# A change to a kernel

A Trainium2 kernel in Tile for eight cores. Each change is traced through the code before it is run; then its result is given, and at the end why.

## The inputs

From the reference program:

~~~python
kernel_name = 'mk_audio_tower_d1_tok_audfeat768_r4_e9f6dd'
~~~

The reference program's inputs, by name, type and shape, before any split over the cores:

~~~text
x: bfloat16 [8, 1024, 192]
L0_tok_w: bfloat16 [192, 1]
L0_tok_b: bfloat16 [1]
L0_attn_Wq: bfloat16 [4, 192, 192]
L0_attn_bq: bfloat16 [4, 192]
L0_attn_Wk: bfloat16 [4, 192, 192]
L0_attn_bk: bfloat16 [4, 192]
L0_attn_Wv: bfloat16 [4, 192, 192]
L0_attn_bv: bfloat16 [4, 192]
L0_attn_Wc: bfloat16 [4, 192, 192]
L0_attn_bc: bfloat16 [4, 192]
L0_attn_Wo: bfloat16 [4, 192, 192]
L0_attn_bo: bfloat16 [4, 192]
L0_attn_g1: bfloat16 [4, 192]
L0_attn_b1: bfloat16 [4, 192]
L0_attn_Wi: bfloat16 [4, 192, 768]
L0_attn_bi: bfloat16 [4, 768]
L0_attn_Wo2: bfloat16 [4, 768, 192]
L0_attn_bo2: bfloat16 [4, 192]
L0_attn_g2: bfloat16 [4, 192]
L0_attn_b2: bfloat16 [4, 192]
L0_ffn_enc_w: bfloat16 [192, 64]
L0_ffn_enc_b: bfloat16 [64]
L0_ffn_sw_w: bfloat16 [64, 8]
L0_ffn_sw_b: bfloat16 [8]
L0_ffn_w1: bfloat16 [8, 192, 64]
L0_ffn_b1: bfloat16 [8, 64]
L0_ffn_w2: bfloat16 [8, 64, 192]
L0_ffn_b2: bfloat16 [8, 192]
~~~

## The kernel

This version passes the check below.

~~~python
import math
from concourse import bass, mybir
import concourse.tile as tile
F32 = mybir.dt.float32
BF = mybir.dt.bfloat16
HF = mybir.dt.float16
I32 = mybir.dt.int32
AF = mybir.ActivationFunctionType
ALU = mybir.AluOpType
AX = mybir.AxisListType
L, H, D, DH, F = 4, 12, 192, 16, 768
NTOK, S = 1024, 717
NB = 6
HW = (384, 333)
QS = 384
ROWS = (128, 128, 128, 128, 128, 77)
SHIFT = 32.0
HP = 6
WV = 3
NG = 3
def input_shard_spec():
    return {"x": (("core_a", "core_b", "hbm"), None, None)}
class K:
    def __init__(self, tc, ins, outs):
        self.tc, self.nc, self.ins, self.outs = tc, tc.nc, ins, outs
    def mm(self, out, lhsT, rhs, start, stop):
        self.nc.tensor.matmul(out, lhsT=lhsT, rhs=rhs, start=start, stop=stop)
    def tr_(self, out, in_, ident):
        self.nc.tensor.transpose(out, in_, ident)
    def st(self, shape, dt, name):
        return self.cp.tile(shape, dt, name=name)
    def t_bank(self):
        self.nt += 1
        return self.T if self.nt % 2 or not self.two else self.acc_bank
    def tr_bank(self, dt):
        return self.t_bank().bitcast(dt)
    def slot(self):
        self.nslot += 1
        return self.S[self.nslot % 3]
    def nat(self, f):
        if self.two:
            ts = [self.t_bank(), self.t_bank()]
            ys = [ts[lb // 2][:, (lb % 2) * D:(lb % 2 + 1) * D] for lb in range(3)]
            for lb in range(3):
                f(lb, ys[lb])
                if lb < 2:
                    yield
            return ys
        y = self.wp.tile([128, 3, D], F32, name="ynat", bufs=1)
        for lbs in ((0, 1), (2,)):
            t = self.t_bank()
            for i, lb in enumerate(lbs):
                f(lb, t[:, i * D:i * D + D])
                if i < len(lbs) - 1:
                    yield
            self.nc.vector.tensor_copy(y[:, lbs[0]:lbs[-1] + 1].rearrange("p a d -> p (a d)"), t[:, 0:len(lbs) * D])
            if lbs[0] == 0:
                yield
        return [y[:, lb] for lb in range(3)]
    def dma(self, out, in_):
        if self.early:
            self.ndma += 1
            self.nc.sync.dma_start(out=out, in_=in_)
        else:
            self.nc.gpsimd.dma_start(out=out, in_=in_)
    def weight_tiles(self):
        w = {}
        for nm, shape in (("WA", [128, 2, D]), ("WB", [128, 2, D]), ("SA", [128, 2, D]), ("SB", [128, 2, D]),
                          ("PA", [128, 2, 3, 128]), ("PB", [128, 2, 3, 128]), ("WoA", [128, D]), ("WoB", [128, D]), ("RBo", [128, D]),
                          ("RBo2", [128, D]), ("WiA", [128, F]), ("WiB", [128, F]), ("W2", [128, 6, D])):
            w[nm] = self.st(shape, BF, "w" + nm)
        z = self.nc.gpsimd
        for nm in ("WB", "SB", "WoB", "RBo", "RBo2", "WiB"):
            z.memset(w[nm][0:64], 0.0)
        for nm in ("PA", "PB"):
            z.memset(w[nm][:], 0.0)
        for m, v in ((0, -4.0 * SHIFT), (1, 1.0)):
            z.memset(w["PB"][0:1, m].rearrange("p g (a d) -> p (g a) d", a=4)[:, :, 16:17], v)
        for nm in ("RBo", "RBo2"):
            z.memset(w[nm][64:128, 0:128], 0.0)
            self.nc.gpsimd.tensor_copy(w[nm][64:128, 128:192], self.idf[64:128, 64:128])
        self.w = w
    def load_proj(self, l):
        ins, dma, w = self.ins, self.dma, self.w
        for tA, tB, names in (("SA", "SB", "qk"), ("WA", "WB", "cv")):
            for m, nm in enumerate(names):
                a = ins["L0_attn_W" + nm]
                dma(w[tA][:, m], a[l, 0:128, :])
                dma(w[tB][64:128, m], a[l, 128:192, :])
                dma(w[tB][0:1, m], ins["L0_attn_b" + nm][l:l + 1, :])
        for src, dst in ((w["SA"], w["PA"]), (w["SB"], w["PB"])):
            for m in range(2):
                self.nc.gpsimd.tensor_copy(dst[:, m].rearrange("p g (a d) -> p (g a) d", a=4)[:, :, 0:DH],
                                           src[:, m].rearrange("p (h d) -> p h d", d=DH))
    def load_ffn(self, l):
        ins, dma, w = self.ins, self.dma, self.w
        dma(w["WoA"][:], ins["L0_attn_Wo"][l, 0:128, :])
        dma(w["WoB"][64:128], ins["L0_attn_Wo"][l, 128:192, :])
        dma(w["RBo"][0:1], ins["L0_attn_bo"][l:l + 1, :])
        dma(w["WiA"][:], ins["L0_attn_Wi"][l, 0:128, :])
        dma(w["WiB"][64:128], ins["L0_attn_Wi"][l, 128:192, :])
        dma(w["RBo2"][0:1], ins["L0_attn_bo2"][l:l + 1, :])
        dma(w["W2"][:], ins["L0_attn_Wo2"][l].rearrange("(k p) n -> p k n", p=128))
    def load(self):
        nc, ins = self.nc, self.ins
        st = self.st
        self.early, self.ndma = True, 0
        ab = [self.E1AB[i // 2][:].rearrange("p r h c -> p (r h c)")[:, (i % 2) * 2304:(i % 2) * 2304 + 2304] for i in range(6)]
        gg = [t[:].rearrange("p h c -> p (h c)") for t in self.G]
        self.x_sb = ab[0].bitcast(BF)[:, 0:8 * D].rearrange("p (j d) -> p j d", j=8)
        self.oh = [ab[1 + j // 3].bitcast(BF)[:, (j % 3) * 768:(j % 3 + 1) * 768] for j in range(8)]
        self.sB = ab[4][:, 0:2048].bitcast(F32)
        self.sS = ab[5][:, 0:2048].bitcast(F32)
        self.jk = [gg[0][:, 0:1024], gg[1][:, 0:1024], gg[2][:, 0:1024], gg[3][:, 0:1024]]
        self.m2 = gg[0][:, 1024:2048].rearrange("p (a b) -> p a b", a=8)
        self.iota = gg[1].bitcast(HF)[:, 1024:1792]
        self.w_b = gg[2][:, 1024:1024 + D]
        xv = ins["x"][0].rearrange("(p j) d -> p j d", j=8)
        nc.sync.dma_start(out=self.x_sb[:, 0:4], in_=xv[:, 0:4])
        nc.scalar.dma_start(out=self.w_b, in_=ins["L0_tok_w"][:, 0].partition_broadcast(128))
        nc.sync.dma_start(out=self.x_sb[:, 4:8], in_=xv[:, 4:8])
        self.tokb = st([128, 1], BF, "tokb")
        nc.scalar.dma_start(out=self.tokb[:], in_=ins["L0_tok_b"][:].partition_broadcast(128))
        self.idf = st([128, 128], F32, "idf")
        nc.gpsimd.memset(self.idf[:], 0.0)
        nc.gpsimd.affine_select(out=self.idf[:], in_=self.idf[:], pattern=[[-1, 128]], compare_op=ALU.not_equal,
                                fill=1.0, base=0, channel_multiplier=1)
        self.idh = st([128, 128], HF, "idh")
        self.idb = st([128, 128], BF, "idb")
        nc.gpsimd.tensor_copy(self.idh[:], self.idf[:])
        nc.gpsimd.tensor_copy(self.idb[:], self.idf[:])
        nc.gpsimd.memset(self.m2, 0.5)
        nc.gpsimd.affine_select(out=self.m2, in_=self.m2, pattern=[[0, 8], [-1, 128]], compare_op=ALU.is_gt,
                                fill=-0.5, base=0, channel_multiplier=1)
        self.m8 = st([128, 8, 8], F32, "m8")
        nc.gpsimd.memset(self.m8[:], 1.0)
        nc.gpsimd.affine_select(out=self.m8[:], in_=self.m8[:], pattern=[[1, 8], [-1, 8]], compare_op=ALU.is_gt,
                                fill=0.0, base=0, channel_multiplier=0)
        for a, nb, base in ((0, 3, 0), (3, 2, 384), (5, 1, 640)):
            nc.gpsimd.iota(self.iota[:, a * 128:(a + nb) * 128], pattern=[[1, nb], [nb, 128]], base=base, channel_multiplier=0,
                           allow_small_or_imprecise_dtypes=True)
        self.negI = st([128, 128], BF, "negI")
        nc.gpsimd.tensor_scalar(self.negI[:], self.idf[:], -1.0, None, op0=ALU.mult)
        self.ones1 = st([128, 1], F32, "ones1")
        nc.gpsimd.memset(self.ones1[:], 1.0)
        self.mhalf = st([128, 3], F32, "mhalf")
        nc.gpsimd.memset(self.mhalf[:], -0.5)
        self.iota8 = st([128, 3, 8], F32, "iota8")
        nc.gpsimd.iota(self.iota8[:], pattern=[[0, 3], [1, 8]], base=0, channel_multiplier=0, allow_small_or_imprecise_dtypes=True)
    def load2(self):
        nc, ins, st = self.nc, self.ins, self.st
        dma = self.dma
        self.weight_tiles()
        self.load_proj(0)
        self.load_ffn(0)
        z = nc.gpsimd
        self.RX = st([128, D], BF, "RX")
        z.memset(self.RX[:], 0.0)
        z.tensor_copy(self.RX[64:128, 128:192], self.idf[64:128, 64:128])
        pv = st([64, 128], BF, "pvrows")
        pw = st([32, 128], BF, "pwrows")
        nc.gpsimd.memset(pv[:], 0.0)
        nc.gpsimd.memset(pw[:], 0.0)
        dma(pv[0:24, :], ins["L0_attn_bi"][:, :].rearrange("l (k p) -> (l k) p", p=128))
        for i, nm in enumerate(("g1", "b1", "g2", "b2")):
            a = ins["L0_attn_" + nm]
            dma(pv[24 + 4 * i:28 + 4 * i, :], a[:, 0:128])
            dma(pw[4 * i:4 * i + 4, 64:128], a[:, 128:192])
        dma(pv[40:44, :], ins["L0_ffn_b1"][:, :].rearrange("(c e) r -> c (e r)", e=2))
        dma(pw[16:17, 0:64], ins["L0_ffn_enc_b"][:].unsqueeze(0))
        self.pvrows, self.pwrows = pv, pw
        self.encA = st([128, 64], BF, "encA")
        self.encB = st([128, 64], BF, "encB")
        z.memset(self.encB[0:64], 0.0)
        dma(self.encA[:], ins["L0_ffn_enc_w"][0:128, :])
        dma(self.encB[64:128], ins["L0_ffn_enc_w"][128:192, :])
        self.sw = st([65, 8], BF, "sw")
        dma(self.sw[0:64, :], ins["L0_ffn_sw_w"][:, :])
        dma(self.sw[64:65, :], ins["L0_ffn_sw_b"][:].unsqueeze(0))
        self.w1A = st([128, 8, 64], BF, "w1A")
        self.w1B = st([128, 8, 64], BF, "w1B")
        z.memset(self.w1B[0:64], 0.0)
        w1 = ins["L0_ffn_w1"]
        dma(self.w1A[:], w1[:, 0:128, :].rearrange("e d r -> d e r"))
        dma(self.w1B[64:128], w1[:, 128:192, :].rearrange("e d r -> d e r"))
        self.w2 = st([128, 4, D], BF, "w2")
        dma(self.w2[:], ins["L0_ffn_w2"][:, :, :].rearrange("(c e) r d -> (e r) c d", e=2))
        self.b2 = st([8, D], BF, "b2")
        dma(self.b2[:], ins["L0_ffn_b2"][:, :])
        z = nc.gpsimd
        self.xT = [(st([128, QS], HF, f"xTA{h}"), st([128, QS], HF, f"xTB{h}")) for h in range(2)]
        self.aT = [(st([128, QS], HF, "aTA"), st([128, QS], HF, "aTB"))] * 2
        self.cxT = [(st([128, QS], HF, "cxTA"), st([128, QS], HF, "cxTB"))] * 2
        self.hT = [st([128, 6, QS], HF, "hT")] * 2
        for A, B in (self.xT[0], self.xT[1], self.aT[0]):
            z.memset(A[:, 320:], 0.0)
            z.memset(B[:], 0.0)
            z.memset(B[0:1, :], 1.0)
        z.memset(self.cxT[0][0][:, 320:], 0.0)
        z.memset(self.cxT[0][1][:], 0.0)
        k1, c1, v1 = st([128, 3, QS], HF, "kTB"), st([128, 3, QS], BF, "cTB"), st([128, 3, H + 2, 17], HF, "VB")
        self.kT = [[st([128, 3, QS], HF, f"kTA{p}"), k1] for p in range(2)]
        self.qT = [st([128, 3, QS], HF, f"qT{h}") for h in range(2)]
        z.memset(self.qT[1][:, :, 320:], 0.0)
        self.cT = [[st([128, 3, QS], BF, f"cTA{p}"), c1] for p in range(2)]
        self.V = [[st([128, 3, H + 2, 17], HF, f"VA{p}"), v1] for p in range(2)]
        for p in range(2):
            for h in range(2 - p):
                z.memset(self.V[p][h][:], 2.0)
                if h:
                    z.memset(self.kT[p][h][:, :, 320:], 0.0)
                    z.memset(self.cT[p][h][:, :, 320:], 0.0)
        self.cn = st([128, 3, H, 32], BF, "cn")
        z.memset(self.cn[:, :, :, 16:], 0.0)
        self.recs = st([128, L, 2, NG, 2, 12], F32, "recs")
        self.h_nat = st([128, NB, D], BF, "h_nat")
        self.out_nat = st([128, NB, D], BF, "out_nat")
    def e_tiles(self):
        st = lambda sh, dt, nm: self.ep.tile(sh, dt, name=nm)
        z = self.nc.gpsimd
        self.E2AA = [st([128, 4, 3 * QS], BF, f"E2AA{i}") for i in range(NG)]
        self.E1AA = [st([128, 4, 768], HF, f"E1AA{i}") for i in range(NG)]
        self.ETs = st([128, 6, 12, 128], HF, "ETs")
        self.ET = [self.ETs[:, i] for i in range(6)]
        every = self.ETs[:].rearrange("p a b c -> p (a b c)").bitcast(BF).rearrange("p (g r f) -> p g r f", g=2, r=8)
        self.every = [every[:, 0], every[:, 1]]
        self.E1AB = [st([128, 3, 4, QS], HF, f"E1AB{i}") for i in range(NG)]
        self.G = [st([128, 4, 3 * QS], BF, f"G{i}") for i in range(4)]
        self.E2X = [self.G[0], self.G[2]]
    def pad_cols(self):
        for t in self.E1AB:
            self.nc.gpsimd.memset(t[:, :, :, 332:], 1.0)
        for t in self.E2X:
            self.nc.gpsimd.memset(t[:, :, 998:], 1.0)
    def e1tba(self, i):
        return self.G[2 * i + 1][:].bitcast(HF).rearrange("p h (l k) -> p (h l) k", k=128)
    def free_tile(self, half):
        return self.G[2 * half + 1][:].rearrange("p h c -> p (h c)")
    def consts2(self):
        nc = self.nc
        self.sel = self.st([8, 512], BF, "sel")
        nc.gpsimd.memset(self.sel[:], 1.0)
        nc.gpsimd.affine_select(out=self.sel[:], in_=self.sel[:], pattern=[[1, 512]], compare_op=ALU.is_ge,
                                fill=0.0, base=0, channel_multiplier=-64)
        nc.gpsimd.affine_select(out=self.sel[:], in_=self.sel[:], pattern=[[-1, 512]], compare_op=ALU.is_ge,
                                fill=0.0, base=63, channel_multiplier=64)
        tr = self.tr_bank(BF)
        self.tr_(tr[:, 0:64], self.pvrows[:, :], self.idb[0:64, 0:64])
        self.tr_(tr[:, 64:96], self.pwrows[:, :], self.idb[0:32, 0:32])
        self.pc = self.st([128, 64], F32, "pc")
        self.pd = self.st([128, 32], F32, "pd")
        nc.vector.tensor_copy(self.pc[:], tr[:, 0:64])
        nc.vector.tensor_copy(self.pd[:], tr[:, 64:96])
    def select(self):
        nc, wp = self.nc, self.wp
        s = wp.tile([128, 8], F32, name="s", bufs=1)
        for j in range(8):
            nc.vector.scalar_tensor_tensor(self.jk[j % 4][:, 0:D], self.x_sb[:, j], 1.0, self.w_b, op0=ALU.mult, op1=ALU.mult,
                                           accum_out=s[:, j:j + 1])
        nc.vector.tensor_scalar(s[:], s[:], self.tokb[:], None, op0=ALU.add)
        sB = self.sB.rearrange("p (a b) -> p a b", a=8)
        nc.vector.tensor_copy(sB, s[:].unsqueeze(2).broadcast_to([128, 8, 128]))
        ns = wp.tile([128, 8], F32, name="ns", bufs=1)
        nc.vector.tensor_scalar(ns[:], s[:], -1.0, None, op0=ALU.mult)
        sr = self.slot()[:].rearrange("p a b -> p (a b)")
        for j in range(8):
            self.tr_(sr[:, j * 128:(j + 1) * 128], sB[:, j], self.idf[:])
        sS = self.sS
        nc.vector.tensor_copy(sS, sr)
        SS = wp.tile([128, 8], F32, name="SS", bufs=1)
        TC = wp.tile([128, 8], F32, name="TC", bufs=1)
        for j in range(8):
            nc.scalar.activation(self.jk[j % 2], sr, AF.Sign, bias=ns[:, j:j + 1], accum_out=SS[:, j:j + 1])
            nc.vector.scalar_tensor_tensor(self.jk[2 + j % 2], sS, s[:, j:j + 1], self.m2.rearrange("p a b -> p (a b)"),
                                           op0=ALU.is_equal, op1=ALU.mult, accum_out=TC[:, j:j + 1])
        eq = wp.tile([128, 8, 8], F32, name="eq", bufs=1)
        nc.vector.tensor_tensor(eq[:], s[:].unsqueeze(2).broadcast_to([128, 8, 8]),
                                s[:].unsqueeze(1).broadcast_to([128, 8, 8]), op=ALU.is_equal)
        nc.vector.tensor_tensor(eq[:], eq[:], self.m8[:], op=ALU.mult)
        cr = wp.tile([128, 8], F32, name="cr", bufs=1)
        nc.vector.tensor_reduce(cr[:], eq[:], axis=AX.X, op=ALU.add)
        nc.vector.tensor_tensor(TC[:], TC[:], cr[:], op=ALU.add)
        rank = wp.tile([128, 8], F32, name="rank", bufs=1)
        nc.vector.tensor_scalar(SS[:], SS[:], 0.5, 512.0, op0=ALU.mult, op1=ALU.add)
        nc.vector.tensor_tensor(rank[:], SS[:], TC[:], op=ALU.add)
        for half in range(2):
            for j in range(8):
                hs = slice(half * QS, half * QS + QS)
                nc.vector.tensor_scalar(self.oh[j][:, hs], self.iota[:, hs], rank[:, j:j + 1], None, op0=ALU.is_equal)
    def pick(self, half):
        nc = self.nc
        hn = self.h_nat[:, half * 3:half * 3 + 3]
        for lbs in ((0, 1), (2,)):
            t = self.t_bank()
            for i, lb in enumerate(lbs):
                b = half * 3 + lb
                for j in range(8):
                    self.mm(t[:, i * D:i * D + D], self.oh[j][:, b * 128:(b + 1) * 128], self.x_sb[:, j], j == 0, j == 7)
            nc.vector.tensor_copy(hn[:, lbs[0]:lbs[-1] + 1].rearrange("p a d -> p (a d)"), t[:, 0:len(lbs) * D])
        yield
        yield from self.ln_T([hn[:, 0], hn[:, 1], hn[:, 2]], half, 1e-5, None, self.xT[half])
    def ln_T(self, ys, half, eps, gb, dst):
        nc, wp = self.nc, self.wp
        n = HW[half]
        st6 = wp.tile([128, 3, 6], F32, name="st6", bufs=2)
        mv = wp.tile([128, 3, 2], F32, name="mv", bufs=2)
        for lb in range(3):
            nc.vector.bn_stats(st6[:, lb], ys[lb])
        for lb in range(3):
            nc.vector.bn_aggr(mv[:, lb], st6[:, lb])
        rstd = wp.tile([128, 3], F32, name="rstd", bufs=2)
        nc.gpsimd.tensor_scalar(rstd[:], mv[:, :, 1], eps, None, op0=ALU.add)
        nc.gpsimd.tensor_tensor(rstd[:], rstd[:], self.mhalf[:], op=ALU.pow)
        z = wp.tile([128, 3, D], HF, name="z16", bufs=2)
        for lb in range(3):
            nc.vector.tensor_scalar(z[:, lb], ys[lb], mv[:, lb, 0:1], rstd[:, lb:lb + 1],
                                    op0=ALU.subtract, op1=ALU.mult)
        yield from self.pad(self.lnwait)
        self.toT(z, half, gb, dst)
        yield
        yield
    def toT(self, z, half, gb, dst):
        nc = self.nc
        n = HW[half]
        tr = self.tr_bank(HF)
        for lb in range(3):
            nr = ROWS[half * 3 + lb]
            self.tr_(tr[:, lb * 128:lb * 128 + nr], z[0:nr, lb, 0:128], self.idh[0:nr, 0:nr])
            self.tr_(tr[:, 384 + lb * 128:384 + lb * 128 + nr], z[0:nr, lb, 64:192], self.idh[0:nr, 0:nr])
        if gb is None:
            nc.vector.tensor_copy(dst[0][:, 0:n], tr[:, 0:n])
            nc.vector.tensor_copy(dst[1][64:128, 0:n], tr[64:128, 384:384 + n])
        else:
            l, gi = gb
            a, b = 24 + 4 * gi + l, 28 + 4 * gi + l
            nc.vector.tensor_scalar(dst[0][:, 0:n], tr[:, 0:n], self.pc[:, a:a + 1], self.pc[:, b:b + 1],
                                    op0=ALU.mult, op1=ALU.add)
            a, b = 4 * gi + l, 4 * gi + 4 + l
            nc.vector.tensor_scalar(dst[1][64:128, 0:n], tr[64:128, 384:384 + n], self.pd[64:128, a:a + 1], self.pd[64:128, b:b + 1],
                                    op0=ALU.mult, op1=ALU.add)
    def qkvc(self, l, half):
        nc, wp, w = self.nc, self.wp, self.w
        p = l % 2
        n = HW[half]
        xA, xB = self.xT[half]
        cn, V = self.cn, self.V[p][half]
        craw = wp.tile([128, 3, D], BF, name="craw", bufs=1)
        sqc = wp.tile([128, 3, D], BF, name="sqc", bufs=1)
        nrm = wp.tile([128, 3, H], F32, name="nrm", bufs=2)
        hd = lambda a: a.rearrange("p (h d) -> p h d", d=DH)
        first = l == 0 and half == 0
        evac = nc.scalar.copy if first else nc.vector.tensor_copy
        def keys(m, dst, gs):
            for g in gs:
                t = self.t_bank()
                self.mm(t[:, 0:n], w["PA"][:, m, g], xA[:, 0:n], True, False)
                self.mm(t[:, 0:n], w["PB"][:, m, g], xB[:, 0:n], False, True)
                evac(dst[:, g, 0:n], t[:, 0:n])
                yield
        for lbs in ((0, 1), (2,)):
            t = self.t_bank()
            for i, lb in enumerate(lbs):
                cs = slice(lb * 128, lb * 128 + 128)
                self.mm(t[:, i * D:i * D + D], xA[:, cs], w["WA"][:, 0], True, False)
                self.mm(t[:, i * D:i * D + D], xB[:, cs], w["WB"][:, 0], False, True)
            ls = slice(lbs[0], lbs[-1] + 1)
            with self.tc.high_priority(offset=60):
                evac(craw[:, ls].rearrange("p a d -> p (a d)"), t[:, 0:len(lbs) * D])
                nc.vector.tensor_tensor(sqc[:, ls], craw[:, ls], craw[:, ls], op=ALU.mult)
                nc.vector.tensor_reduce(nrm[:, ls], sqc[:, ls].rearrange("p b (h d) -> p b h d", d=DH), axis=AX.X, op=ALU.add)
            yield
        with self.tc.high_priority(offset=60):
            nf = nrm[:].rearrange("p b h -> p (b h)")
            y = wp.tile([128, 36], F32, name="nwt", bufs=2)
            tt = wp.tile([128, 36], F32, name="tt", bufs=2)
            nc.vector.tensor_scalar(y[:].bitcast(I32), nf.bitcast(I32), -0.5, 1597463007.0, op0=ALU.mult, op1=ALU.add)
            for _ in range(2):
                nc.vector.scalar_tensor_tensor(tt[:], nf, -0.5, y[:], op0=ALU.mult, op1=ALU.mult)
                nc.vector.tensor_tensor(tt[:], tt[:], y[:], op=ALU.mult)
                nc.vector.scalar_tensor_tensor(y[:], tt[:], 1.5, y[:], op0=ALU.add, op1=ALU.mult)
            nc.vector.tensor_tensor(cn[:, :, :, 0:DH], craw[:].rearrange("p b (h d) -> p b h d", d=DH),
                                    y[:].rearrange("p (b h) -> p b h", h=H).unsqueeze(3).broadcast_to([128, 3, H, DH]),
                                    op=ALU.mult)
        yield from keys(1, self.kT[p][half], (0, 1, 2))
        yield from keys(0, self.qT[half], (0, 1, 2))
        yield from self.transpose_c(l, half)
        for lbs in ((0, 1), (2,)):
            t = self.t_bank()
            for i, lb in enumerate(lbs):
                cs = slice(lb * 128, lb * 128 + 128)
                self.mm(t[:, i * D:i * D + D], xA[:, cs], w["WA"][:, 1], True, False)
                self.mm(t[:, i * D:i * D + D], xB[:, cs], w["WB"][:, 1], False, True)
            nc.vector.tensor_copy(V[:, lbs[0]:lbs[-1] + 1, 0:H, 0:DH],
                                  t[:, 0:len(lbs) * D].rearrange("p (b h d) -> p b h d", h=H, d=DH))
            yield
    def transpose_c(self, l, half):
        nc, n = self.nc, HW[half]
        for gs in ((0, 1), (2,)):
            tr = self.tr_bank(BF)
            for gi, g in enumerate(gs):
                for lb in range(3):
                    nr = ROWS[half * 3 + lb]
                    self.tr_(tr[:, gi * QS + lb * 128:gi * QS + lb * 128 + nr],
                             self.cn[0:nr, lb, 4 * g:4 * g + 4].rearrange("p h d -> p (h d)"), self.idb[0:nr, 0:nr])
            ng = len(gs)
            nc.vector.tensor_copy(self.cT[l % 2][half][:, gs[0]:gs[0] + ng, 0:n],
                                  tr[:, 0:ng * QS].rearrange("p (t q) -> p t q", t=ng)[:, :, 0:n])
            yield
    def units(self, ks, qs, pieces, out, scale):
        sl = [self.slot(), self.slot()]
        o, lead = 0, None
        for rl, a, b in pieces:
            for h4 in (2, 3, 0, 1):
                ps = slice(32 * h4, 32 * h4 + 32)
                with self.tc.high_priority(offset=150):
                    m = self.nc.tensor.matmul(sl[h4 // 2][:, h4 % 2, o:o + b - a], lhsT=ks[ps, rl * 128:rl * 128 + 128],
                                              rhs=qs[ps, a:b], start=True, stop=True)
                if lead is None:
                    lead = m
                else:
                    self.tc.add_manual_dep(m.ins, lead.ins.name,
                                      mybir.DependencyInfo(mybir.DependencyClass.NoSync, mybir.DependencyReason.DATA),
                                      reason="row groups together")
            o += b - a
        for i in range(2):
            self.nc.scalar.activation(out(i), sl[i][:, :, 0:o], AF.Exp, scale=scale)
        yield 0
        yield 1
    def sc2(self, l, g, kh, qh, dst):
        ks, qs = self.kT[l % 2][kh][:, g], self.qT[qh][:, g]
        if qh == 0:
            us = [(rl * QS, [(rl, 0, QS)]) for rl in range(3)]
        else:
            us = [(0, [(0, 0, 333), (1, 0, 179)]), (512, [(1, 179, 333), (2, 0, 333)])]
        for o, pieces in us:
            w = sum(b - a for _, a, b in pieces)
            yield from self.units(ks, qs, pieces, lambda i: dst[:, 2 * i:2 * i + 2, o:o + w], 0.25)
    def sc1x(self, l, g, dst):
        c = self.cT[l % 2]
        for rl in range(3):
            for i in self.units(c[0][:, g], c[1][:, g], [(rl, 0, HW[1])],
                                lambda i: dst[:, rl, 2 * i:2 * i + 2, 0:HW[1]], -1.0):
                yield None if i else rl
    def sc1(self, l, g, qh, dst):
        c = self.cT[l % 2][qh][:, g]
        n = HW[qh]
        for o, pieces in ((0, [(0, 0, n)]), (QS, [(1, 128, 384), (2, 256, n)])):
            yield from self.units(c, c, pieces, lambda i: dst[:, 2 * i:2 * i + 2, o:o + n], -1.0)
    def sym2(self, g):
        for i in range(2):
            self.sym(self.E1AA[g][:, 2 * i:2 * i + 2].rearrange("p h c -> p (h c)"), self.ET[2 * g + i], 12)
    def sym(self, src, dst, nblk):
        self.nc.sync.dma_start_transpose(out=dst, in_=src)
    def pv(self, l, g, qh, m, first):
        nc, p = self.nc, l % 2
        self.nacc += 1
        slot = self.nacc % 2
        acc = self.accs[:, slot, 0:204]
        av = acc.rearrange("p (l h d) -> p l h d", h=4, l=3)
        for lb in range(3):
            for h4 in range(4):
                h = 4 * g + h4
                cs = slice(lb * 128, lb * 128 + 128)
                ops = []
                for r in range(NB):
                    kh, rl = r // 3, r % 3
                    kr = ROWS[r]
                    late = 0
                    if m == 1:
                        o = rl * HW[qh] + lb * 128
                        e = ((self.E2AA[g], self.E2X[g % 2]), (self.E2X[g % 2], self.E2AA[g]))[kh][qh][0:kr, h4, o:o + 128]
                    elif kh == qh:
                        if rl <= lb:
                            o = (0, 384, 640)[rl] + (lb - rl) * 128
                            e = self.E1AA[g][0:kr, h4, o:o + 128]
                        else:
                            e = self.ET[2 * g + h4 // 2][0:kr, (h4 % 2) * 6 + {(1, 0): 1, (2, 0): 2, (2, 1): 4}[(rl, lb)]]
                            late = 1
                    elif kh == 0:
                        e = self.E1AB[g][0:kr, rl, h4, cs]
                    else:
                        e = self.e1tba(g % 2)[0:kr, (lb * 4 + h4) * 3 + rl]
                        late = 2
                    ops.append((late, r, e, self.V[p][kh][0:kr, rl, h:h + WV].rearrange("p h d -> p (h d)")))
                ops.sort(key=lambda o: o[:2])
                for i, (_, _, a, b) in enumerate(ops):
                    o = (4 * lb + h4) * 17
                    self.mm(self.accs[:, slot, o:o + 17 * WV], a, b, i == 0, i == len(ops) - 1)
                if h4 % 2:
                    yield
        ev = self.wp.tile([128, 12, 17], F32, name="ev", bufs=2)
        nc.vector.tensor_copy(ev[:].rearrange("p c d -> p (c d)"), acc)
        if m == 0:
            a0 = ev[:].rearrange("p (l h) d -> p l (h d)", l=3)
            nc.vector.scalar_tensor_tensor(a0, self.V[p][qh][:, :, 4 * g:4 * g + 4].rearrange("p l h d -> p l (h d)"),
                                           1.0 - math.exp(-1.0), a0, op0=ALU.mult, op1=ALU.add)
        rec = self.recs[:, l, qh, g, m]
        nc.vector.reciprocal(rec, ev[:, :, 16])
        cn = self.wp.tile([128, 12, DH], F32, name="cm" if first else "cn2", bufs=3 if first else 2)
        nc.gpsimd.tensor_tensor(cn[:], ev[:, :, 0:DH], rec.unsqueeze(2).broadcast_to([128, 12, DH]), op=ALU.mult)
        if first:
            self.cm[g] = cn
        else:
            nc.gpsimd.tensor_tensor(self.ctx[qh][:, :, 4 * g * DH:(4 * g + 4) * DH],
                                    cn[:].rearrange("p (l h) d -> p l (h d)", l=3),
                                    self.cm[g][:].rearrange("p (l h) d -> p l (h d)", l=3), op=ALU.add)
        self.pvdone.add((l, g, qh, m))
    def tail(self, l, half):
        nc, wp = self.nc, self.wp
        n = HW[half]
        cA, cB = self.cxT[half]
        self.toT(self.ctx[half], half, None, (cA, cB))
        yield
        xA, xB = self.xT[half]
        aA, aB = self.aT[half]
        def wo(lb, y):
            cs = slice(lb * 128, lb * 128 + 128)
            self.mm(y, xB[:, cs], self.w["RBo"][:], True, False)
            self.mm(y[:, 0:128], xA[:, cs], self.idb[:], False, False)
            self.mm(y, cA[:, cs], self.w["WoA"][:], False, False)
            self.mm(y, cB[:, cs], self.w["WoB"][:], False, True)
        ys = yield from self.nat(wo)
        yield from self.ln_T(ys, half, 1e-12, (l, 0), (aA, aB))
        yield from self.pad(9 if half else 6)
        hT = self.hT[half]
        for k in range(0, 6, 2):
            s = self.slot()
            for i in range(2):
                ks = slice((k + i) * 128, (k + i) * 128 + 128)
                self.mm(s[:, i, 0:n], self.w["WiA"][:, ks], aA[:, 0:n], True, False)
                self.mm(s[:, i, 0:n], self.w["WiB"][:, ks], aB[:, 0:n], False, True)
            for i in range(2):
                c = l * 6 + k + i
                nc.scalar.activation(hT[:, k + i, 0:n], s[:, i, 0:n], AF.Gelu, bias=self.pc[:, c:c + 1])
        yield
        def wo2(lb, y):
            cs = slice(lb * 128, lb * 128 + 128)
            self.mm(y, aB[:, cs], self.w["RBo2"][:], True, False)
            self.mm(y[:, 0:128], aA[:, cs], self.idb[:], False, False)
            for k in range(6):
                self.mm(y, hT[:, k, cs], self.w["W2"][:, k], False, k == 5)
        ys = yield from self.nat(wo2)
        yield from self.ln_T(ys, half, 1e-12, (l, 2), (xA, xB))
        yield
    def moe(self, half):
        nc, wp = self.nc, self.wp
        n = HW[half]
        xA, xB = self.xT[half]
        tA, tB = self.aT[half]
        h2 = self.free_tile(half)[:, 0:6 * D].bitcast(F32).rearrange("p (a d) -> p a d", a=3)
        yield from self.pad(4)
        for lbs in ((0, 1), (2,)):
            t = self.t_bank()
            for i, lb in enumerate(lbs):
                cs = slice(lb * 128, lb * 128 + 128)
                y = t[:, i * D:i * D + D]
                self.mm(y, self.idb[:], self.h_nat[:, half * 3 + lb], True, False)
                self.mm(y[:, 0:128], xA[:, cs], self.idb[:], False, False)
                self.mm(y, xB[:, cs], self.RX[:], False, True)
            nc.vector.tensor_copy(h2[:, lbs[0]:lbs[-1] + 1].rearrange("p a d -> p (a d)"), t[:, 0:len(lbs) * D])
        yield
        yield from self.ln_T([h2[:, lb] for lb in range(3)], half, 1e-5, None, (tA, tB))
        yield from self.pad(4)
        t = self.t_bank()
        self.mm(t[0:64, 0:n], self.encA[:], tA[:, 0:n], True, False)
        self.mm(t[0:64, 0:n], self.encB[:], tB[:, 0:n], False, True)
        e1 = self.free_tile(half).bitcast(HF)[:, 6 * D:6 * D + 4 * QS]
        eT = e1[0:65, 0:QS]
        nc.gpsimd.memset(eT[64:65, :], 1.0)
        nc.gpsimd.memset(eT[0:64, 320:], 0.0)
        nc.vector.tensor_scalar(eT[0:64, 0:n], t[0:64, 0:n], self.pd[0:64, 16:17], None, op0=ALU.add)
        t = self.t_bank()
        for lb in range(3):
            self.mm(t[:, lb * 8:lb * 8 + 8], eT[:, lb * 128:lb * 128 + 128], self.sw[:], True, True)
        lg = wp.tile([128, 3, 8], F32, name="lg", bufs=2)
        nc.vector.tensor_copy(lg[:].rearrange("p a e -> p (a e)"), t[:, 0:24])
        mx = wp.tile([128, 3], F32, name="mx", bufs=2)
        nc.vector.tensor_reduce(mx[:], lg[:], axis=AX.X, op=ALU.max)
        df = wp.tile([128, 3, 8], F32, name="df", bufs=2)
        mxb = mx[:].unsqueeze(2).broadcast_to([128, 3, 8])
        nc.vector.tensor_tensor(df[:], lg[:], mxb, op=ALU.subtract)
        ex = wp.tile([128, 3, 8], F32, name="ex", bufs=2)
        yield from self.pad(6)
        nc.scalar.activation(ex[:].rearrange("p a e -> p (a e)"), df[:].rearrange("p a e -> p (a e)"), AF.Exp)
        sm = wp.tile([128, 3], F32, name="sm", bufs=2)
        nc.vector.tensor_reduce(sm[:], ex[:], axis=AX.X, op=ALU.add)
        nc.vector.reciprocal(sm[:], sm[:])
        ix = wp.tile([128, 3, 8], F32, name="ix", bufs=2)
        nc.vector.tensor_scalar(ix[:], df[:], 0.0, 100.0, op0=ALU.is_lt, op1=ALU.mult)
        nc.vector.tensor_tensor(ix[:], ix[:], self.iota8[:], op=ALU.add)
        mi = wp.tile([128, 3], F32, name="mi", bufs=2)
        nc.vector.tensor_reduce(mi[:], ix[:], axis=AX.X, op=ALU.min)
        nc.vector.tensor_tensor(ix[:], ix[:], mi[:].unsqueeze(2).broadcast_to([128, 3, 8]), op=ALU.is_equal)
        gt = wp.tile([128, 3, 8], HF, name="gt", bufs=2)
        nc.vector.tensor_tensor(gt[:], ix[:], sm[:].unsqueeze(2).broadcast_to([128, 3, 8]), op=ALU.mult)
        tr = self.tr_bank(HF)
        for lb in range(3):
            self.tr_(tr[0:8, lb * 128:lb * 128 + 128], gt[:, lb], self.idh[:])
        gT = e1[0:8, QS:2 * QS]
        nc.vector.tensor_copy(gT, tr[0:8, 0:QS])
        yield from self.pad(6)
        hg = self.free_tile(half).bitcast(HF)[:, 6 * D + 4 * QS:6 * D + 8 * QS].rearrange("p (a c) -> p a c", c=QS)
        nc.gpsimd.memset(hg[:, :, 320:], 0.0)
        for c in range(4):
            s = self.slot()
            t = s[:, 0]
            self.mm(t[:, 0:n], self.w1A[:, 2 * c:2 * c + 2].rearrange("p e r -> p (e r)"), tA[:, 0:n], True, False)
            self.mm(t[:, 0:n], self.w1B[:, 2 * c:2 * c + 2].rearrange("p e r -> p (e r)"), tB[:, 0:n], False, True)
            h1 = e1[:, (2 + c % 2) * QS:(3 + c % 2) * QS]
            nc.scalar.activation(h1[:, 0:n], t[:, 0:n], AF.Gelu, bias=self.pc[:, 40 + c:41 + c])
            t = s[:, 1]
            self.mm(t[:, 0:n], self.sel[:, c * 128:c * 128 + 128], gT[:, 0:n], True, True)
            nc.vector.tensor_tensor(hg[:, c, 0:n], h1[:, 0:n], t[:, 0:n], op=ALU.mult)
        on = self.out_nat[:, half * 3:half * 3 + 3]
        for lbs in ((0, 1), (2,)):
            t = self.t_bank()
            for i, lb in enumerate(lbs):
                cs = slice(lb * 128, lb * 128 + 128)
                self.mm(t[:, i * D:i * D + D], gT[:, cs], self.b2[:], True, False)
                for c in range(4):
                    self.mm(t[:, i * D:i * D + D], hg[:, c, cs], self.w2[:, c], False, c == 3)
            ls = slice(lbs[0], lbs[-1] + 1)
            nc.vector.tensor_tensor(on[:, ls].rearrange("p a d -> p (a d)"), t[:, 0:len(lbs) * D],
                                    h2[:, ls].rearrange("p a d -> p (a d)"), op=ALU.add)
        yield
    def run(self):
        tc, nc = self.tc, self.nc
        with tc.sbuf_pool(name="const", bufs=1) as self.cp, \
                tc.sbuf_pool(name="work", bufs=2) as self.wp, tc.psum_pool(name="psum", bufs=1) as self.pp:
            with tc.sbuf_pool(name="E", bufs=1) as self.ep:
                self.bg, self.pvq, self.ctx, self.pvdone = [], [], [None, None], set()
                with tc.manual_schedule(engines={mybir.EngineType.Activation}):
                    self.accs = self.pp.tile([128, 2, 256], F32, tag="pv", bufs=1, name="pv_ps")
                    self.acc_bank = self.accs[:].rearrange("p a b -> p (a b)")
                    self.S = [self.pp.tile([128, 2, 512], F32, tag=f"s{i}", bufs=1, name=f"s_ps{i}") for i in range(3)]
                    self.T = self.pp.tile([128, 512], F32, tag="t", bufs=1, name="t_ps")[:]
                    self.nslot = self.nacc = self.nt = 0
                    self.two, self.lnwait = True, 0
                    self.cm = {}
                    self.e_tiles()
                    self.load()
                    self.select()
                    self.load2()
                    for gen in (self.pick(0), self.qkvc(0, 0)):
                        for _ in gen:
                            pass
                    self.early = False
                    self.bg.append(self.second_half())
                    for l in range(L):
                        self.layer(l)
                    self.pv_flush()
                    self.two = True
                    flag = self.check()
                    for _ in self.tail(L - 1, 1):
                        pass
                bad = nc.values_load(flag[0:1, 0:1], min_val=0, max_val=1)
                with tc.If(bad > 0):
                    self.slow()
                self.gather_half(0)
                for _ in self.moe(1):
                    pass
                self.gather_half(1)
                self.gather()
    def check(self):
        nc, wp = self.nc, self.wp
        r = self.recs[:].rearrange("p l q h m c -> p (l q h m c)")
        n = L * 2 * HP * 12
        ge = self.E2AA[0][:].rearrange("p b c -> p (b c)")[:, 0:n]
        le = self.E2AA[1][:].rearrange("p b c -> p (b c)")[:, 0:n]
        cnt = wp.tile([128, 1], F32, name="cnt", bufs=1)
        nc.vector.tensor_scalar(ge, r, 1e-33, None, op0=ALU.is_ge)
        nc.vector.scalar_tensor_tensor(le, r, 1e30, ge, op0=ALU.is_le, op1=ALU.mult, accum_out=cnt[:])
        t = self.t_bank()
        self.mm(t[0:1, 0:1], cnt[:], self.ones1[:], True, True)
        flag = wp.tile([1, 1], I32, name="flag", bufs=1)
        nc.vector.tensor_scalar(flag[:], t[0:1, 0:1], float(128 * n), None, op0=ALU.is_lt)
        return flag
    def slow(self):
        nc, wp = self.nc, self.wp
        run = lambda g: [None for _ in g]
        for half in range(2):
            hn = self.h_nat[:, half * 3:half * 3 + 3]
            run(self.ln_T([hn[:, lb] for lb in range(3)], half, 1e-5, None, self.xT[half]))
        for l in range(L):
            self.load_proj(l)
            self.load_ffn(l)
            for half in range(2):
                run(self.qkvc(l, half))
            for half in range(2):
                ctx = self.ctx[half] = wp.tile([128, 3, D], HF, name=f"ctx{half}", bufs=1)
                nc.gpsimd.memset(ctx[:, 2], 0.0)
                for lb in range(3):
                    for h in range(H):
                        for m in range(2):
                            self.slow_rows(l, half, lb, h, m, ctx)
                run(self.tail(l, half))
        run(self.moe(0))
    def slow_rows(self, l, half, lb, h, m, ctx):
        nc, wp, p = self.nc, self.wp, l % 2
        g, ps = h // 4, slice(32 * (h % 4), 32 * (h % 4) + 32)
        nr = ROWS[half * 3 + lb]
        cs = slice(lb * 128, lb * 128 + nr)
        q = (self.cT[p][half], self.qT[half])[m]
        ks = (self.cT, self.kT)[m][p]
        i = (h * 2 + m) % 2
        s = self.slot()[:].rearrange("p a b -> p (a b)")[0:nr]
        diag = lb * 128 + half * QS
        for o, kh, a, b in ((0, 0, 0, 384), (384, 1, 0, 128), (512, 1, 128, 333)):
            eye = m == 0 and o <= diag < o + b - a
            self.mm(s[:, o:o + b - a], q[ps, g, cs], ks[kh][ps, g, a:b], True, not eye)
            if eye:
                self.mm(s[:, diag:diag + nr], self.negI[0:nr, 0:nr], self.idb[0:nr, 0:nr], False, True)
        sc = (-1.0, 0.25)[m]
        mx = wp.tile([128, 1], F32, name="smx", bufs=2)
        nc.vector.tensor_reduce(mx[0:nr], s[:, 0:S], axis=AX.X, op=(ALU.min, ALU.max)[m])
        nc.vector.tensor_scalar(mx[0:nr], mx[0:nr], -sc, None, op0=ALU.mult)
        e = self.E1AB[m][:].rearrange("p a b c -> p (a b c)")[:, i * 768:i * 768 + 768]
        nc.gpsimd.memset(e, 0.0)
        nc.scalar.activation(e[0:nr, 0:S], s[:, 0:S], AF.Exp, bias=mx[0:nr], scale=sc)
        et = self.G[2 * m + i][:].rearrange("p b c -> p (b c)").bitcast(HF)[:, 0:768].rearrange("p (b q) -> p b q", b=6)
        self.sym(e, et, 6)
        t = self.t_bank()
        for r in range(NB):
            kr = ROWS[r]
            self.mm(t[:, 0:17], et[0:kr, r], self.V[p][r // 3][0:kr, r % 3, h], r == 0, r == NB - 1)
        rc = wp.tile([128, 1], F32, name="src", bufs=2)
        nc.vector.reciprocal(rc[0:nr], t[0:nr, 16:17])
        o = ctx[0:nr, lb, h * DH:(h + 1) * DH]
        if m == 0:
            nc.vector.tensor_scalar(o, t[0:nr, 0:DH], rc[0:nr], None, op0=ALU.mult)
        else:
            nc.vector.scalar_tensor_tensor(o, t[0:nr, 0:DH], rc[0:nr], o, op0=ALU.mult, op1=ALU.add)
    def second_half(self):
        self.consts2()
        yield
        yield from self.pick(1)
        yield from self.qkvc(0, 1)
        self.pad_cols()
    def pad(self, n):
        for _ in range(n):
            yield
    def fill(self, gen):
        for _ in gen:
            self.pv_step(self.pvrate)
            self.bg_step()
    def pv_step(self, n=1):
        while self.pvq and n:
            try:
                next(self.pvq[0])
                n -= 1
            except StopIteration:
                self.pvq.pop(0)
    def pv_until(self, *key):
        while key not in self.pvdone:
            self.pv_step()
    def pv_flush(self):
        self.pv_step(10 ** 6)
    def bg_step(self):
        while self.bg:
            try:
                w = next(self.bg[0])
            except StopIteration:
                self.bg.pop(0)
                continue
            break
    def bg_flush(self):
        while self.bg:
            for _ in self.bg.pop(0):
                pass
    def post(self, l, half):
        while (l, NG - 1, half, 1) not in self.pvdone:
            yield
        self.pvrate = 1
        yield from self.pad(2)
        self.two = half == 1
        yield from self.tail(l, half)
        if l < L - 1:
            yield from self.qkvc(l + 1, half)
        else:
            yield from self.moe(half)
    def layer(self, l):
        self.pvrate = 3
        self.two = not self.pvq
        for g in range(NG):
            if g == 2:
                self.pv_flush()
            self.fill(self.sc1(l, g, 0, self.E1AA[g]))
            self.sym2(g)
            self.fill(self.sc2(l, g, 0, 0, self.E2AA[g]))
        self.bg_flush()
        self.two = False
        if l:
            self.load_ffn(l)
        if l < L - 1:
            self.load_proj(l + 1)
        self.pvrate = 1
        self.ctx[0] = self.wp.tile([128, 3, D], HF, name="ctx0", bufs=1)
        def queue(g, qh, m, first):
            self.pvq.append(self.pv(l, g, qh, m, first))
        def ab(g):
            for rl in self.sc1x(l, g, self.E1AB[g]):
                if rl is not None:
                    self.sym(self.E1AB[g][:, rl].rearrange("p h c -> p (h c)"),
                             self.e1tba(g % 2)[:, rl * 12:rl * 12 + 12], 12)
                self.pv_step(self.pvrate)
                self.bg_step()
        def ba(g):
            self.fill(self.sc2(l, g, 1, 0, self.E2X[g % 2]))
        for g in range(NG):
            ab(g)
            queue(g, 0, 0, True)
            ba(g)
            self.pv_until(l, g, 0, 0)
            queue(g, 0, 1, False)
        self.ctx[1] = self.wp.tile([128, 3, D], HF, name="ctx1", bufs=1)
        self.bg.append(self.post(l, 0))
        def bb(g):
            self.fill(self.sc1(l, g, 1, self.E1AA[g]))
            self.sym2(g)
        self.pvrate = 2
        bb(0)
        for g in range(NG):
            if g == 2:
                self.pv_until(l, 0, 1, 1)
            self.fill(self.sc2(l, g, 0, 1, self.E2X[g % 2]))
            queue(g, 1, 0, True)
            self.fill(self.sc2(l, g, 1, 1, self.E2AA[g]))
            queue(g, 1, 1, False)
            if g < NG - 1:
                bb(g + 1)
        self.bg_flush()
        if l < L - 1:
            self.bg.append(self.post(l, 1))
    def gather_half(self, half):
        tc, every = self.tc, self.every[half]
        mine = self.out_nat[:, half * 3:half * 3 + 3].rearrange("p b d -> p (b d)")
        with tc.collective(replica_groups=[list(range(8))], shared_outs=[every], sems=1) as cc:
            (recv,) = cc.sems
            cc.remote_dma_broadcast_einops(every, mine, remote_sem=recv, repeat="R p f -> S p R f")
            cc.wait_inc(recv, 16, acquire=[every])
        out = self.outs[0]
        for r in range(8):
            ev = every[:, r]
            eng = (self.nc.sync, self.nc.gpsimd)[r % 2]
            if half == 0:
                eng.dma_start(out=out[r, 0:384, :].rearrange("(p b) d -> p (b d)", b=3), in_=ev)
            else:
                eng.dma_start(out=out[r, 384:640, :].rearrange("(p b) d -> p (b d)", b=2), in_=ev[:, 0:2 * D])
        if half:
            for r in range(8):
                eng = (self.nc.sync, self.nc.gpsimd)[r % 2]
                eng.dma_start(out=out[r, 640:S, :], in_=every[0:77, r, 2 * D:3 * D])
    def gather(self):
        pass
def kernel(tc, ins, outs):
    K(tc, ins, outs).run()
~~~

## The check

Each version is built for the chip and then run in the instruction-level simulator with its race detector on. The run must end, and the outputs must be finite and agree with the reference within bounds. A version can fail by a data race, a semaphore race, a deadlock, NaN or inf, wrong values, a read of memory that it has not written, or a refusal by the build. The simulator fills memory that was never written with NaN and refuses most reads of bytes that still belong to an earlier tile. Tile gives a tile its slot at its first write; tiles of one tag take their slots in the order in which the code first writes them, while other ready work may be reordered; a deadlock over slots is found when the kernel is built. The race detector takes semaphore waits and drains, with what follows from them, as order. Queue order serves between TensorE's matmuls and transposes, except in the row-tile case below; on another engine it does not order a compute instruction's write after an earlier compute instruction's read, whatever the distance. It also counts as data races, when nothing orders them, two engines on one PSUM bank and 32-partition quadrant, reads included; two matmuls from different row tiles of one tiling mode into one bank and quadrant; and two Pool instructions in which different Q7 cores both read or both write the same 16 partitions, the cores being counted from each operand's start partition. A wait on an engine's compute instruction covers its earlier compute instructions. Most reads of SBUF or PSUM bytes last written under another tensor's name are refused, padding included.

## Change 1, to the kernel above

~~~diff
--- before.py
+++ after.py
@@ -357,19 +357,28 @@
                 self.mm(t[:, 0:n], w["PB"][:, m, g], xB[:, 0:n], False, True)
                 evac(dst[:, g, 0:n], t[:, 0:n])
                 yield
-        for lbs in ((0, 1), (2,)):
-            t = self.t_bank()
-            for i, lb in enumerate(lbs):
-                cs = slice(lb * 128, lb * 128 + 128)
-                self.mm(t[:, i * D:i * D + D], xA[:, cs], w["WA"][:, 0], True, False)
-                self.mm(t[:, i * D:i * D + D], xB[:, cs], w["WB"][:, 0], False, True)
-            ls = slice(lbs[0], lbs[-1] + 1)
-            with self.tc.high_priority(offset=60):
-                evac(craw[:, ls].rearrange("p a d -> p (a d)"), t[:, 0:len(lbs) * D])
-                nc.vector.tensor_tensor(sqc[:, ls], craw[:, ls], craw[:, ls], op=ALU.mult)
+        two = self.two
+        with self.tc.high_priority(offset=60):
+            cs_ = []
+            for lbs in ((0, 1), (2,)):
+                t = self.t_bank()
+                for i, lb in enumerate(lbs):
+                    cs = slice(lb * 128, lb * 128 + 128)
+                    self.mm(t[:, i * D:i * D + D], xA[:, cs], w["WA"][:, 0], True, False)
+                    self.mm(t[:, i * D:i * D + D], xB[:, cs], w["WB"][:, 0], False, True)
+                ls = slice(lbs[0], lbs[-1] + 1)
+                m = len(lbs)
+                c = t[:, 0:m * D]
+                if not two:
+                    evac(craw[:, ls].rearrange("p a d -> p (a d)"), c)
+                    c = craw[:, ls].rearrange("p a d -> p (a d)")
+                cs_.append((ls, m, c))
+                if two:
+                    nc.scalar.activation(sqc[:, ls].rearrange("p a d -> p (a d)"), c, AF.Square) if first else \
+                        nc.vector.tensor_tensor(sqc[:, ls].rearrange("p a d -> p (a d)"), c, c, op=ALU.mult)
+                else:
+                    nc.vector.tensor_tensor(sqc[:, ls].rearrange("p a d -> p (a d)"), c, c, op=ALU.mult)
                 nc.vector.tensor_reduce(nrm[:, ls], sqc[:, ls].rearrange("p b (h d) -> p b h d", d=DH), axis=AX.X, op=ALU.add)
-            yield
-        with self.tc.high_priority(offset=60):
             nf = nrm[:].rearrange("p b h -> p (b h)")
             y = wp.tile([128, 36], F32, name="nwt", bufs=2)
             tt = wp.tile([128, 36], F32, name="tt", bufs=2)
@@ -378,12 +387,15 @@
                 nc.vector.scalar_tensor_tensor(tt[:], nf, -0.5, y[:], op0=ALU.mult, op1=ALU.mult)
                 nc.vector.tensor_tensor(tt[:], tt[:], y[:], op=ALU.mult)
                 nc.vector.scalar_tensor_tensor(y[:], tt[:], 1.5, y[:], op0=ALU.add, op1=ALU.mult)
-            nc.vector.tensor_tensor(cn[:, :, :, 0:DH], craw[:].rearrange("p b (h d) -> p b h d", d=DH),
-                                    y[:].rearrange("p (b h) -> p b h", h=H).unsqueeze(3).broadcast_to([128, 3, H, DH]),
-                                    op=ALU.mult)
+            for ls, m, c in cs_:
+                nc.vector.tensor_tensor(cn[:, ls, :, 0:DH], c.rearrange("p (b h d) -> p b h d", b=m, d=DH),
+                                        y[:].rearrange("p (b h) -> p b h", h=H)[:, ls].unsqueeze(3).broadcast_to([128, m, H, DH]),
+                                        op=ALU.mult)
+        yield
+        yield
+        yield from self.transpose_c(l, half)
         yield from keys(1, self.kT[p][half], (0, 1, 2))
         yield from keys(0, self.qT[half], (0, 1, 2))
-        yield from self.transpose_c(l, half)
         for lbs in ((0, 1), (2,)):
             t = self.t_bank()
             for i, lb in enumerate(lbs):
@@ -497,11 +509,12 @@
         rec = self.recs[:, l, qh, g, m]
         nc.vector.reciprocal(rec, ev[:, :, 16])
         cn = self.wp.tile([128, 12, DH], F32, name="cm" if first else "cn2", bufs=3 if first else 2)
-        nc.gpsimd.tensor_tensor(cn[:], ev[:, :, 0:DH], rec.unsqueeze(2).broadcast_to([128, 12, DH]), op=ALU.mult)
+        eng = nc.vector if g == NG - 1 and not first else nc.gpsimd
+        eng.tensor_tensor(cn[:], ev[:, :, 0:DH], rec.unsqueeze(2).broadcast_to([128, 12, DH]), op=ALU.mult)
         if first:
             self.cm[g] = cn
         else:
-            nc.gpsimd.tensor_tensor(self.ctx[qh][:, :, 4 * g * DH:(4 * g + 4) * DH],
+            eng.tensor_tensor(self.ctx[qh][:, :, 4 * g * DH:(4 * g + 4) * DH],
                                     cn[:].rearrange("p (l h) d -> p l (h d)", l=3),
                                     self.cm[g][:].rearrange("p (l h) d -> p l (h d)", l=3), op=ALU.add)
         self.pvdone.add((l, g, qh, m))
@@ -521,7 +534,7 @@
             self.mm(y, cB[:, cs], self.w["WoB"][:], False, True)
         ys = yield from self.nat(wo)
         yield from self.ln_T(ys, half, 1e-12, (l, 0), (aA, aB))
-        yield from self.pad(9 if half else 6)
+        yield from self.pad(7 if half else 6)
         hT = self.hT[half]
         for k in range(0, 6, 2):
             s = self.slot()
~~~

### Trace

1. Hunks in order.
 - `qkvc`, first hunk: `two = self.two` is sampled once. The c matmuls move inside `high_priority(offset=60)` and the yield inside the loop goes. With `two`, `craw` is skipped and `c` is the PSUM slice `t[:, 0:m * D]`. The square is an ACT `Square` when `first`, otherwise a VectorE `tensor_tensor` of `c` with `c`.
 - `qkvc`, second hunk: the `cn` multiply is split per `lbs` and reads `c`. Two yields follow, and `transpose_c` moves ahead of `keys`.
 - `pv`: for g = 2 and m = 1, the two final multiply/add instructions go to VectorE.
 - `tail`: `pad(9 ...)` becomes `pad(7 ...)` for half 1.

2. Shapes of the new slices. For lbs (0,1), m = 2 and `c` is [128, 384] fp32, which is 1536 bytes, inside one bank. For (2,), m = 1 and `c` is [128, 192]. `c.rearrange("p (b h d) -> p b h d", b=m, d=DH)` gives [128, 2, 12, 16] and [128, 1, 12, 16]. `cn[:, ls, :, 0:DH]` and the broadcast `y` slice have the same shapes. In the nested scope `m` does not disturb `keys(m, ...)`, which has its own parameter. The shapes hold.

3. Do the two held PSUM slices survive until the `cn` multiply? With `two` True, `t_bank` alternates `self.T` and `acc_bank` by the parity of `nt`, so two consecutive calls return different banks. No yield stands between the first matmul and the last `cn` multiply, so no other generator emits a write to either bank in between. Later users (`transpose_c`, `keys`) are emitted after the reads, and the tracker orders their writes. With `two` False both calls return T, but then `evac` copies to `craw` before the second matmuls are emitted. The held data is intact in both modes.

4. Does `acc_bank` collide with a live `pv` accumulation? `post(l, 1)` waits for `(l, NG - 1, 1, 1)` in `pvdone`, the last queued `pv` of the layer. New `pv` generators are queued only after `self.bg_flush()` in the next layer. Nothing is being accumulated in `accs` when half 1 runs with `two` True. `post(l, 0)` sets `self.two = half == 1`, that is False, so it uses T alone. This closes at `post`.

5. The `first` case, `qkvc(0, 0)`: `run` has set `self.two, self.lnwait = True, 0`, so ACT executes `Square` on `c` from PSUM into bf16 `sqc`. One PSUM input on ScalarE is legal. ACT is under `manual_schedule`, so it keeps code order, and the square's inputs come from matmuls that precede it. The VectorE read of the same bank in the `cn` multiply follows `nrm`, which follows `sqc`, so a semaphore chain separates the two engines on that bank.

6. Which calls reach the branch that is `two` and not `first`? In `layer(0)`, `self.two = not self.pvq` with an empty queue gives True. `second_half` runs in `bg` during the first loop: `consts2`, `pick(1)`, then `qkvc(0, 1)`. The counts: `sc1` for one g yields 4 times (two pieces sets, two yields each) and `sc2` with qh = 0 yields 6, so the loop gives 30 background steps, and `bg_flush` would finish any rest. Nothing sets `self.two` False before that flush. So `qkvc(0, 1)` samples `two` = True with `first` = False. `post(l, 1)` sets it True too, so `qkvc(1, 1)`, `qkvc(2, 1)` and `qkvc(3, 1)` take the same branch. The branch is reached on every build.

7. What does that branch issue? `nc.vector.tensor_tensor(sqc[:, ls].rearrange("p a d -> p (a d)"), c, c, op=ALU.mult)`, where `c` is `t[:, 0:m * D]`. Here `t` is `self.T` or `acc_bank`, both from `self.pp`, the PSUM pool. Both tensor inputs are PSUM operands. The Trainium skill (PSUM — Partial Sum Buffer) states that a VectorE instruction may take at most one tensor input from PSUM, and that a second one is read as zeros with no error from the chip. The listed exceptions are pointer scalars and the two `MATCH_VALUE_LOAD` pairs; `tensor_tensor` is neither. That both operands name the same bytes is not an exception either.

8. Does anything in the old code place two PSUM tensors in one VectorE instruction? The removed lines squared `craw`, an SBUF tile, after `evac`. In `moe`, `hg` takes `h1` from SBUF and `t` from PSUM, and the output add takes `t` and `h2` from SBUF. So the operand pair is new with this change. The `cn` multiply, with `c` in PSUM and `y` in SBUF, has one PSUM input and is allowed.

9. If the instruction were to run as the chip does it, what follows? `sqc` = 0, so `nrm` = 0. The seed bits 1597463007 give y about 1.3e19, and two Newton rounds multiply by 1.5 each, to about 3e19. `cn` is then c times 3e19, and a score is a sum of products of order c squared times 9e38, which overflows fp32 for ordinary c. Inf reaches `AF.Exp` and the sums. `slow` would call `qkvc` with `two` still True and repeat it for the calls after the first. That outcome would be non-finite values.

10. `pv` on VectorE: `ev`, `rec` and `cm[2]` are SBUF, all starting at partition 0, so no quadrant mismatch. `cm[2]` is written by Pool and read by VectorE, which the tracker joins. `ctx` columns 128 to 191 are disjoint from the columns Pool writes for g = 0 and 1. Tag `cn2` keeps two slots and one write order. Clean.

11. `transpose_c` before `keys`: `self.cn` is complete when it is emitted. Readers of `cT` are emitted after `bg_flush` or after `post`. The total of yields in `qkvc` stays 12. `pad(7)` only shifts background pacing. `craw` stays unwritten in `two` mode and nothing reads it there, so it takes no slot.

12. Weighing. The certain departure is the VectorE multiply with two PSUM tensor inputs, present in the instruction stream of `qkvc(0, 1)` on every schedule. The printed lines do not show whether the builder tests this rule. A refusal would be met before any run; if it is let through and modelled as on the chip, inf appears; if the simulator reads both inputs, the values agree. Nothing else found stands against a pass. The forecast is a refusal by the build on the operand rule, with real doubt.

Verdict before the run: the build refuses it (chance of passing: 35 in 100).

### Result

The version was refused by the build.

~~~text
AssertionError: tensor_tensor: in0 and in1 cannot both be in PSUM; an instruction reads at most one non-scalar input from PSUM (copy one to SBUF first)
~~~

## Trying a fix

Step 7 found this fault: with `two` True and `first` False, the `tensor_tensor` into `sqc` takes `c` as both in0 and in1, the message's two PSUM inputs. A repair needs a single PSUM input; ScalarE's `Square`, already used when `first`, supplies it without restoring `craw`.

~~~diff
--- before.py
+++ after.py
@@ -375,6 +375,5 @@
                 cs_.append((ls, m, c))
                 if two:
-                    nc.scalar.activation(sqc[:, ls].rearrange("p a d -> p (a d)"), c, AF.Square) if first else \
-                        nc.vector.tensor_tensor(sqc[:, ls].rearrange("p a d -> p (a d)"), c, c, op=ALU.mult)
+                    nc.scalar.activation(sqc[:, ls].rearrange("p a d -> p (a d)"), c, AF.Square)
                 else:
                     nc.vector.tensor_tensor(sqc[:, ls].rearrange("p a d -> p (a d)"), c, c, op=ALU.mult)
~~~

`Square` reads one operand, so every `two` call becomes legal, and the `else` arm squares only SBUF `craw`. The new risk is ScalarE work between the `Exp` calls under `manual_schedule`. Its inputs are all produced by earlier code, so no cycle is expected, and the chain `sqc`, `nrm`, `y`, `cn` separates the two readers of each bank. A fault elsewhere in the change, hidden until now by the refusal, remains possible. Chance of passing: 85 in 100.

The patched version passed the check.

The run confirms that the patched version builds and passes the check, though it was not run on a chip. The patch cures the fault: each square now has one tensor input, or two in SBUF. It gives up squaring on VectorE in the `two` arm, and `Square` joins the code-ordered ScalarE queue. Copying `c` to `craw` and squaring that would also serve. No hunk was tested alone.

## Why change 1 failed

The PSUM page of the Trainium skill sets the deciding rule: a VectorE instruction may take at most one tensor input from PSUM. The refusal shows that one slice named twice counts as two. Before the change `evac` filled `craw`, an SBUF tile, and the square read that. `qkvc(0, 1)` is likely the call that raised the assertion, being the first that is `two` and not `first`. The build refuses the version, so no program exists.

The trace in hindsight. The forecast was right, by the real cause. Step 7 decided it, and step 6 showed that the arm is reached. One clause of step 11 is false: not every reader of `cT` follows `bg_flush` or `post`, since `sc1(0, g, 0, ...)` in `layer(0)` reads `cT[0][0]` before either. It is still emitted after the writes, because `run` exhausts `qkvc(0, 0)` first, so the step's conclusion stands. Recounted: 3 × (4 + 6) = 30 background steps; 12 yields in `qkvc` before and after; 1536 bytes for two blocks of `D`; columns 128 to 191 for g = 2. The conclusion of step 8 holds; in the output add of `moe`, `t` is in PSUM and only `h2` in SBUF. Step 12 left open whether the builder tests the rule; the message settles that it does. No second fault showed: the patched version keeps the VectorE `pv` lines, the reordered `transpose_c`, `pad(7 if half else 6)` and the `cn` multiply from PSUM, and passes.

To carry over. When a change removes a PSUM-to-SBUF copy and lets later instructions read PSUM directly, check each VectorE reader for a second PSUM tensor input, including a square written as one slice times itself, and follow the flags to see which arm each call takes.
